# A change to a kernel

A Trainium2 kernel in Tile for eight cores. Each change is traced through the code before it is run; then its result is given, and at the end why.

## The inputs

From the reference program:

~~~python
kernel_name = 'mk_sandwich_d1_jaxref_r8_ee4014'
~~~

The reference program's inputs, by name, type and shape, before any split over the cores:

~~~text
L0_attn_x: bfloat16 [16, 256, 128]
L0_attn_Wq: bfloat16 [128, 128]
L0_attn_Wk: bfloat16 [128, 128]
L0_attn_Wv: bfloat16 [128, 128]
L0_ffn_ln1_g: bfloat16 [128]
L0_ffn_ln1_b: bfloat16 [128]
L0_ffn_ln2_g: bfloat16 [128]
L0_ffn_ln2_b: bfloat16 [128]
L0_ffn_mha_wq: bfloat16 [2, 128, 16, 8]
L0_ffn_mha_bq: bfloat16 [2, 16, 8]
L0_ffn_mha_wk: bfloat16 [2, 128, 16, 8]
L0_ffn_mha_bk: bfloat16 [2, 16, 8]
L0_ffn_mha_wv: bfloat16 [2, 128, 16, 8]
L0_ffn_mha_bv: bfloat16 [2, 16, 8]
L0_ffn_mha_wo: bfloat16 [2, 16, 8, 128]
L0_ffn_mha_bo: bfloat16 [2, 128]
L0_ffn_mha_rw: bfloat16 [128, 2]
L0_ffn_mha_rb: bfloat16 [2]
L0_ffn_ffn_rw: bfloat16 [128, 8]
L0_ffn_ffn_rb: bfloat16 [8]
L0_ffn_fw1: bfloat16 [8, 128, 256]
L0_ffn_fw2: bfloat16 [8, 256, 128]
~~~

## The kernel

This version passes the check below.

~~~python
import numpy as np
import ml_dtypes
import concourse.bass as bass
from concourse import mybir
F32 = mybir.dt.float32
BF16 = mybir.dt.bfloat16
U32 = mybir.dt.uint32
ACT = mybir.ActivationFunctionType
ALU = mybir.AluOpType
ALL = ("core_a", "core_b", "hbm")
NB = 2
SHIFT = 60.0
def input_shard_spec():
    return {"L0_attn_x": (ALL, None, None)}
def _consts():
    c = np.zeros((128, 132), np.float32)
    c[:, :128] = np.eye(128)
    p = np.arange(128)
    for j in range(4):
        c[:, 128 + j] = ((p % 32) // 8 == j)
    return c.astype(ml_dtypes.bfloat16)
def kernel(tc, ins, outs):
    nc = tc.nc
    out = outs[0]
    g_ = lambda n: ins["L0_ffn_" + n]
    const_d = nc.inline_tensor(_consts(), name="consts_tab")
    with tc.sbuf_pool(name="cst", bufs=1) as cst, \
         tc.sbuf_pool(name="wk", bufs=2) as wk, \
         tc.sbuf_pool(name="ex", bufs=3) as exq, \
         tc.psum_pool(name="ps", bufs=1) as ps:
        _n = [0]
        def T(pool, shape, dt, tag=None, **kw):
            _n[0] += 1
            if pool is cst:
                return pool.tile(shape, dt, name=f"{tag}_{_n[0]}", tag=tag, **kw)
            return pool.tile(shape, dt, name=f"{tag}_{_n[0]}", tag=tag, **kw)
        def P(shape, dt, tag="m"):
            _n[0] += 1
            return ps.tile(shape, dt, name=f"p{tag}_{_n[0]}", tag=tag, bufs={"m": 1, "c": 1, "s": 3}[tag])
        xs = []
        for b in range(NB):
            x = T(cst, [128, 2, 128], BF16, f"x{b}")
            nc.sync.dma_start(out=x[:], in_=ins["L0_attn_x"][b].rearrange("(p t) d -> p t d", t=2))
            xs.append(x)
        con = T(cst, [128, 132], BF16, "con")
        nc.scalar.dma_start(out=con[:], in_=const_d[:, :])
        ident = con[:, 0:128]
        msk = con[:, 128:132]
        w_a = []
        for n, eng in (("Wq", nc.scalar), ("Wk", nc.sync), ("Wv", nc.scalar)):
            w = T(cst, [128, 128], BF16, n)
            eng.dma_start(out=w[:], in_=ins["L0_attn_" + n][:, :])
            w_a.append(w)
        def load(name, shape, src, eng=nc.gpsimd, dt=BF16):
            t = T(cst, shape, dt, name)
            eng.dma_start(out=t[:], in_=src)
            return t
        col = lambda ap: ap.rearrange("(d o) -> d o", o=1)
        g1 = load("g1", [128, 1], col(g_("ln1_g")))
        b1 = load("b1", [128, 1], col(g_("ln1_b")))
        g2 = load("g2", [128, 1], col(g_("ln2_g")), nc.sync)
        b2 = load("b2", [128, 1], col(g_("ln2_b")), nc.sync)
        mwq = load("mwq", [128, 2, 128], g_("mha_wq").rearrange("m d h k -> d m (h k)"), nc.sync)
        mwk = load("mwk", [128, 2, 128], g_("mha_wk").rearrange("m d h k -> d m (h k)"), nc.sync)
        mwv = load("mwv", [128, 2, 128], g_("mha_wv").rearrange("m d h k -> d m (h k)"), nc.sync)
        mwo = load("mwo", [128, 2, 128], g_("mha_wo").rearrange("m h k d -> (h k) m d"), nc.sync)
        bq = load("bq", [128, 2], g_("mha_bq").rearrange("m h k -> (h k) m"), nc.sync)
        bv = load("bv", [128, 2], g_("mha_bv").rearrange("m h k -> (h k) m"), nc.sync)
        bo = load("bo", [1, 2, 128], g_("mha_bo").rearrange("(o m) d -> o m d", o=1), nc.sync)
        mrw = load("mrw", [128, 2], g_("mha_rw")[:, :], nc.sync)
        mrb = load("mrb", [1, 2], g_("mha_rb").rearrange("(o m) -> o m", o=1), nc.sync)
        frw = load("frw", [128, 8], g_("ffn_rw")[:, :], nc.sync)
        frb = load("frb", [1, 8], g_("ffn_rb").rearrange("(o m) -> o m", o=1), nc.sync)
        fw1 = load("fw1", [128, 8, 256], g_("fw1").rearrange("e d f -> d e f"), nc.sync)
        fw2 = load("fw2", [128, 8, 2, 128], g_("fw2").rearrange("e (c p) d -> p e c d", p=128), nc.sync)
        mhalf = T(cst, [128, 4], F32, "mhalf")
        nc.gpsimd.memset(mhalf[:], -0.5)
        ebase = T(cst, [128, 4], F32, "ebase")
        nc.gpsimd.memset(ebase[:], float(np.e))
        ones = T(cst, [1, 128], F32, "ones")
        nc.gpsimd.memset(ones[:], 1.0)
        vaug = []
        for b in range(NB):
            row = []
            for i in range(3):
                v = T(cst, [128, 2, 16, 9], BF16, f"vaug{b}{i}")
                nc.gpsimd.memset(v[:], 1.0)
                row.append(v)
            vaug.append(row)
        wT = []
        for i, w in enumerate(w_a):
            p = P([128, 128], BF16, "s")
            nc.tensor.transpose(p[:], w[:], ident)
            t = T(cst, [128, 128], BF16, f"wT{i}")
            nc.vector.tensor_copy(t[:], p[:])
            wT.append(t)
        frwf = T(cst, [128, 8], F32, "frwf")
        nc.vector.tensor_copy(frwf[:], frw[:])
        mrwf = T(cst, [128, 2], F32, "mrwf")
        nc.vector.tensor_copy(mrwf[:], mrw[:])
        rbf = T(cst, [1, 10], F32, "rbf")
        nc.vector.tensor_copy(rbf[:, 0:2], mrb[:])
        nc.vector.tensor_copy(rbf[:, 2:10], frb[:])
        def stats(src, tag):
            st = T(wk, [128, 2, 6], F32, tag + "st")
            mv = T(wk, [128, 2, 2], F32, tag + "mv")
            for t in range(2):
                nc.vector.bn_stats(st[:, t, :], src[:, t, :])
                nc.vector.bn_aggr(mv[:, t, :], st[:, t, :])
            return mv
        def rstd(mv, a, c, tag):
            r = T(wk, [128, 2], F32, tag + "r")
            nc.gpsimd.tensor_scalar(r[:], mv[:, :, 1], float(a), float(c), ALU.mult, ALU.add)
            r2 = T(wk, [128, 2], F32, tag + "r2")
            nc.gpsimd.tensor_tensor(r2[:], r[:], mhalf[:, 0:2], ALU.pow)
            return r2
        def norm(dst, src, mv, r, eng=None):
            eng = eng or nc.vector
            for t in range(2):
                eng.tensor_scalar(dst[:, t, :], src[:, t, :], mv[:, t, 0:1], r[:, t:t + 1], ALU.subtract, ALU.mult)
        def transpose2(src, tag, ptag):
            p = P([128, 2, 128], BF16, ptag)
            for t in range(2):
                nc.tensor.transpose(p[:, t, :], src[:, t, :], ident)
            return p
        def bc(ap, shape):
            return ap.to_broadcast(shape)
        def centered(zT, zsum, tag):
            zc = T(wk, [128, 256], BF16, tag + "zc")
            nc.vector.tensor_scalar(zc[:], zT[:], 256.0, zsum[:], ALU.mult, ALU.subtract)
            return zc
        def qk(zT, zc, wq, wkk, bqc, tag, ptag):
            pq = P([128, 256], F32, ptag)
            nc.tensor.matmul(pq[:], wq, zT[:], start=True, stop=True)
            qm = T(wk, [128, 4, 256], BF16, tag + "qm")
            q_b = pq[:].unsqueeze(1).to_broadcast([128, 4, 256])
            m_b = msk.unsqueeze(2).to_broadcast([128, 4, 256])
            if bqc is None:
                nc.vector.tensor_tensor(qm[:], q_b, m_b, ALU.mult)
            else:
                nc.vector.scalar_tensor_tensor(qm[:], q_b, bqc, m_b, ALU.add, ALU.mult)
            pk = P([128, 256], F32, ptag)
            nc.tensor.matmul(pk[:], wkk, zc[:], start=True, stop=True)
            kT = T(wk, [128, 256], BF16, tag + "kT")
            nc.vector.tensor_copy(kT[:], pk[:])
            return qm, kT
        def attention(qm, kT, va, scale):
            ctx = P([128, 2, 16, 9], F32, "c")
            for jp in range(2):
                e = T(exq, [128, 2, 2, 2, 2, 256], BF16, "e")
                for kt in range(2):
                    for gp in range(2):
                        s = P([128, 2, 512], F32, "s")
                        for gi in range(2):
                            g = 2 * gp + gi
                            nc.tensor.matmul(
                                s[:, gi, :],
                                kT[32 * g:32 * g + 32, kt * 128:(kt + 1) * 128],
                                qm[32 * g:32 * g + 32, 2 * jp:2 * jp + 2, :].rearrange("p a b -> p (a b)"),
                                start=True, stop=True)
                        nc.scalar.activation(
                            e[:, kt, gp].rearrange("p a b c -> p (a b c)"),
                            s[:].rearrange("p a b -> p (a b)"),
                            ACT.Exp, bias=-SHIFT, scale=float(scale))
                for gp in range(2):
                    for gi in range(2):
                        for jj in range(2):
                            h = 4 * (2 * gp + gi) + 2 * jp + jj
                            for qt in range(2):
                                for kt in range(2):
                                    nc.tensor.matmul(
                                        ctx[:, qt, h, :],
                                        e[:, kt, gp, gi, jj, qt * 128:(qt + 1) * 128],
                                        va[:, kt, h, :],
                                        start=(kt == 0), stop=(kt == 1))
            return ctx
        def ctx_norm(ctx, tag, dt):
            r = T(wk, [128, 2, 16], F32, tag + "rc")
            nc.vector.reciprocal(r[:], ctx[:, :, :, 8])
            o = T(wk, [128, 2, 128], dt, tag + "o")
            nc.vector.tensor_tensor(
                o[:].rearrange("p t (h k) -> p (t h) k", k=8),
                ctx[:].rearrange("p t h k -> p (t h) k")[:, :, 0:8],
                r[:].rearrange("p t h -> p (t h)").unsqueeze(2).to_broadcast([128, 32, 8]),
                ALU.mult)
            return o
        st = [dict() for _ in range(NB)]
        def prep1(b, ptag):
            S = st[b]
            tag = f"a{b}"
            mv = stats(xs[b], tag)
            r = rstd(mv, 1.0, 1e-5, tag)
            z = T(wk, [128, 2, 128], BF16, "z1")
            norm(z, xs[b], mv, r)
            pz = transpose2(z, tag, ptag)
            zT = T(wk, [128, 256], BF16, "z1T")
            zsum = T(wk, [128, 1], F32, "z1s")
            nc.vector.tensor_scalar(zT[:], pz[:].rearrange("p a b -> p (a b)"), 1.0, None, ALU.mult, ALU.add, accum_out=zsum[:])
            zc = centered(zT, zsum, "z1")
            S["qm"], S["kT"] = qk(zT, zc, wT[0][:], wT[1][:], None, "a1", ptag)
            pv = P([128, 2, 128], F32, ptag)
            for t in range(2):
                nc.tensor.matmul(pv[:, t, :], zT[:, t * 128:(t + 1) * 128], wT[2][:], start=True, stop=True)
            nc.vector.tensor_copy(vaug[b][0][:, :, :, 0:8].rearrange("p t h k -> p (t h) k"), pv[:].rearrange("p t (h k) -> p (t h) k", k=8))
        def attn1(b):
            S = st[b]
            S["ctx"] = attention(S["qm"], S["kT"], vaug[b][0], 1.0 / (256.0 * np.sqrt(128.0)))
        def post1(b, ptag):
            S = st[b]
            o = ctx_norm(S["ctx"], "a1", F32)
            mv = stats(o, "o1")
            r = rstd(mv, 1.0, 1e-5, "o1")
            o2 = T(wk, [128, 2, 128], F32, "o2")
            norm(o2, o, mv, r)
            x1 = T(wk, [128, 2, 128], F32, "x1")
            nc.vector.tensor_tensor(x1[:], o2[:], xs[b][:], ALU.add)
            S["x1"] = x1
            mv = stats(x1, "n1")
            r12 = rstd(mv, 1.0 + 1e-6, 1e-6 * 1e-5, "n1")
            t1 = T(wk, [128, 2, 128], BF16, "t1")
            norm(t1, x1, mv, r12)
            r1 = rstd(mv, 1.0, 1e-5, "y1")
            y = T(wk, [128, 2, 128], F32, "y")
            norm(y, x1, mv, r1, nc.gpsimd)
            S["y"] = y
            pz = transpose2(t1, "n1", ptag)
            nT = T(wk, [128, 256], BF16, "nT")
            ns = T(wk, [128, 1], F32, "ns")
            nc.vector.scalar_tensor_tensor(nT[:], pz[:].rearrange("p a b -> p (a b)"), g1[:], b1[:].to_broadcast([128, 256]), ALU.mult, ALU.add, accum_out=ns[:])
            zc = centered(nT, ns, "n1")
            S["nT"] = nT
            S["m"] = []
            for m in range(2):
                S["m"].append(qk(nT, zc, mwq[:, m, :], mwk[:, m, :], bq[:, m:m + 1], f"m{m}", ptag))
            pv = P([128, 2, 2, 128], F32, ptag)
            for t in range(2):
                nc.tensor.matmul(pv[:, t].rearrange("p a b -> p (a b)"), nT[:, t * 128:(t + 1) * 128], mwv[:].rearrange("p a b -> p (a b)"), start=True, stop=True)
            for m in range(2):
                nc.vector.tensor_copy(vaug[b][1 + m][:, :, :, 0:8], pv[:, :, m, :].rearrange("p t (h k) -> p t h k", k=8))
            nsb = T(wk, [128, 128], F32, "nsb")
            nc.vector.tensor_scalar(nsb[:], ns[:].to_broadcast([128, 128]), 1.0 / 256.0, None, ALU.mult)
            pl = P([128, 2], F32, ptag)
            nc.tensor.matmul(pl[:], nsb[:], mrwf[:], start=True, stop=False)
            nc.tensor.matmul(pl[:], ones[:], rbf[:, 0:2], start=False, stop=True)
            lg = T(wk, [128, 2], F32, "lg")
            nc.vector.tensor_copy(lg[:], pl[:])
            mx = T(wk, [128, 1], F32, "mx")
            nc.vector.tensor_reduce(mx[:], lg[:], mybir.AxisListType.X, ALU.max)
            nc.vector.tensor_scalar(lg[:], lg[:], mx[:], None, ALU.subtract)
            pe = T(wk, [128, 2], F32, "pe")
            nc.gpsimd.tensor_tensor(pe[:], ebase[:, 0:2], lg[:], ALU.pow)
            sm = T(wk, [128, 1], F32, "sm")
            nc.vector.tensor_reduce(sm[:], pe[:], mybir.AxisListType.X, ALU.add)
            rs = T(wk, [128, 1], F32, "rs")
            nc.vector.reciprocal(rs[:], sm[:])
            pm = T(wk, [128, 2], F32, "pm")
            nc.vector.tensor_scalar(pm[:], pe[:], rs[:], None, ALU.mult)
            S["wo"] = []
            for m in range(2):
                w = T(wk, [128, 128], BF16, f"wop{m}")
                nc.gpsimd.tensor_scalar(w[:], mwo[:, m, :], pm[:, m:m + 1], None, ALU.mult)
                S["wo"].append(w)
            pc = P([1, 128], F32, ptag)
            for m in range(2):
                nc.tensor.matmul(pc[:], bv[:, m:m + 1], S["wo"][m][:], start=(m == 0), stop=(m == 1))
            cr = T(wk, [1, 128], F32, "cr")
            nc.vector.scalar_tensor_tensor(cr[:], bo[:, 0, :], pm[0:1, 0:1], pc[:], ALU.mult, ALU.add)
            cr2 = T(wk, [1, 128], F32, "cr2")
            nc.vector.scalar_tensor_tensor(cr2[:], bo[:, 1, :], pm[0:1, 1:2], cr[:], ALU.mult, ALU.add)
            S["cr"] = cr2
        def attn2(b, m, ptag):
            S = st[b]
            qm, kT = S["m"][m]
            ctx = attention(qm, kT, vaug[b][1 + m], 1.0 / (256.0 * np.sqrt(8.0)))
            o = ctx_norm(ctx, f"m{m}", BF16)
            p = transpose2(o, "c", ptag)
            cT = T(wk, [128, 2, 128], BF16, f"cT{m}")
            nc.vector.tensor_copy(cT[:], p[:])
            S[f"cT{m}"] = cT
        def post2(b, ptag):
            S = st[b]
            po = P([128, 2, 128], F32, ptag)
            for t in range(2):
                nc.tensor.matmul(po[:, t, :], S["cT0"][:, t, :], S["wo"][0][:], start=True, stop=False)
                nc.tensor.matmul(po[:, t, :], ones[:], S["cr"][:], start=False, stop=False)
                nc.tensor.matmul(po[:, t, :], S["cT1"][:, t, :], S["wo"][1][:], start=False, stop=True)
            x2 = T(wk, [128, 2, 128], F32, "x2")
            nc.vector.tensor_tensor(x2[:], po[:], S["y"][:], ALU.add)
            S["x2"] = x2
            mv = stats(x2, "n2")
            r = rstd(mv, 1.0, 1e-6, "n2")
            t2 = T(wk, [128, 2, 128], BF16, "t2")
            norm(t2, x2, mv, r)
            pz = transpose2(t2, "n2", ptag)
            nT = T(wk, [128, 256], BF16, "n2T")
            ns = T(wk, [128, 1], F32, "ns2")
            nc.vector.scalar_tensor_tensor(nT[:], pz[:].rearrange("p a b -> p (a b)"), g2[:], b2[:].to_broadcast([128, 256]), ALU.mult, ALU.add, accum_out=ns[:])
            nsb = T(wk, [128, 128], F32, "nsb2")
            nc.vector.tensor_scalar(nsb[:], ns[:].to_broadcast([128, 128]), 1.0 / 256.0, None, ALU.mult)
            pl = P([128, 8], F32, ptag)
            nc.tensor.matmul(pl[:], nsb[:], frwf[:], start=True, stop=False)
            nc.tensor.matmul(pl[:], ones[:], rbf[:, 2:10], start=False, stop=True)
            lg = T(wk, [128, 8], F32, "lg2")
            nc.vector.tensor_copy(lg[:], pl[:])
            m8 = T(wk, [128, 8], F32, "m8")
            nc.vector.max(m8[:], lg[:])
            i8 = T(wk, [128, 8], U32, "i8")
            nc.vector.max_index(i8[:], m8[:], lg[:])
            d = T(wk, [128, 1], F32, "d")
            nc.vector.tensor_tensor(d[:], m8[:, 1:2], m8[:, 0:1], ALU.subtract)
            e2 = T(wk, [128, 1], F32, "e2")
            nc.gpsimd.tensor_tensor(e2[:], ebase[:, 0:1], d[:], ALU.pow)
            p1 = T(wk, [128, 2], F32, "p1")
            nc.vector.tensor_scalar(p1[:, 1:2], e2[:], 1.0, None, ALU.add)
            nc.vector.reciprocal(p1[:, 0:1], p1[:, 1:2])
            nc.vector.tensor_tensor(p1[:, 1:2], p1[:, 0:1], e2[:], ALU.mult)
            ev = [nc.tensor.value_load(i8[0:1, k:k + 1], min_val=0, max_val=7) for k in range(2)]
            acc = x2
            for k in range(2):
                ph = P([128, 2, 256], F32, "s")
                for c in range(2):
                    nc.tensor.matmul(ph[:, c, :], fw1[:, bass.ds(ev[k], 1), c * 128:(c + 1) * 128].rearrange("p a b -> p (a b)"), nT[:], start=True, stop=True)
                h = T(wk, [128, 2, 256], BF16, f"h{k}")
                nc.scalar.activation(h[:].rearrange("p a b -> p (a b)"), ph[:].rearrange("p a b -> p (a b)"), ACT.Gelu)
                pe = P([128, 2, 128], F32, "s")
                for t in range(2):
                    for c in range(2):
                        nc.tensor.matmul(pe[:, t, :], h[:, c, t * 128:(t + 1) * 128], fw2[:, bass.ds(ev[k], 1), c, :].rearrange("p a b -> p (a b)"), start=(c == 0), stop=(c == 1))
                f = T(wk, [128, 2, 128], F32, f"f{k}")
                nc.vector.scalar_tensor_tensor(f[:].rearrange("p a b -> p (a b)"), pe[:].rearrange("p a b -> p (a b)"), p1[:, k:k + 1], acc[:].rearrange("p a b -> p (a b)"), ALU.mult, ALU.add)
                acc = f
            mv = stats(acc, "fo")
            r = rstd(mv, 1.0, 1e-5, "fo")
            ln = T(wk, [128, 2, 128], F32, "lnf")
            norm(ln, acc, mv, r)
            res = T(wk, [128, 256], BF16, f"res{b}")
            nc.vector.tensor_tensor(res[:], ln[:].rearrange("p a b -> p (a b)"), S["x1"][:].rearrange("p a b -> p (a b)"), ALU.add)
            S["res"] = res
        prep1(0, "s")
        attn1(0)
        prep1(1, "s")
        attn1(1)
        post1(0, "m")
        attn2(0, 0, "m")
        post1(1, "m")
        attn2(0, 1, "m")
        attn2(1, 0, "m")
        attn2(1, 1, "m")
        every = [T(cst, [128, 8, 256], BF16, f"every{b}") for b in range(NB)]
        with tc.collective(replica_groups=[list(range(8))], shared_outs=[e[:] for e in every], sems=NB) as cc:
            for b in range(NB):
                post2(b, "m")
                cc.remote_dma_broadcast_einops(every[b][:], st[b]["res"][:], remote_sem=cc.sems[b], repeat="R p f -> S p R f")
            for b in range(NB):
                cc.wait_inc(cc.sems[b], 16, acquire=[every[b][:]])
        for b in range(NB):
            nc.sync.dma_start(out=out.rearrange("(r b) (p t) d -> b p r (t d)", b=NB, t=2)[b], in_=every[b][:])
~~~

## The check

Each version is built for the chip and then run in the instruction-level simulator with its race detector on. The run must end, and the outputs must be finite and agree with the reference within bounds. A version can fail by a data race, a semaphore race, a deadlock, NaN or inf, wrong values, a read of memory that it has not written, or a refusal by the build. The simulator fills memory that was never written with NaN and refuses most reads of bytes that still belong to an earlier tile. Tile gives a tile its slot at its first write; tiles of one tag take their slots in the order in which the code first writes them, while other ready work may be reordered; a deadlock over slots is found when the kernel is built. The race detector takes semaphore waits and drains, with what follows from them, as order. Queue order serves between TensorE's matmuls and transposes, except in the row-tile case below; on another engine it does not order a compute instruction's write after an earlier compute instruction's read, whatever the distance. It also counts as data races, when nothing orders them, two engines on one PSUM bank and 32-partition quadrant, reads included; two matmuls from different row tiles of one tiling mode into one bank and quadrant; and two Pool instructions in which different Q7 cores both read or both write the same 16 partitions, the cores being counted from each operand's start partition. A wait on an engine's compute instruction covers its earlier compute instructions. Most reads of SBUF or PSUM bytes last written under another tensor's name are refused, padding included.

## Change 1, to the kernel above

~~~diff
--- before.py
+++ after.py
@@ -37,113 +37,138 @@
         def P(shape, dt, tag="m"):
             _n[0] += 1
             return ps.tile(shape, dt, name=f"p{tag}_{_n[0]}", tag=tag, bufs={"m": 1, "c": 1, "s": 3}[tag])
-        xs = []
-        for b in range(NB):
-            x = T(cst, [128, 2, 128], BF16, f"x{b}")
-            nc.sync.dma_start(out=x[:], in_=ins["L0_attn_x"][b].rearrange("(p t) d -> p t d", t=2))
-            xs.append(x)
-        con = T(cst, [128, 132], BF16, "con")
-        nc.scalar.dma_start(out=con[:], in_=const_d[:, :])
-        ident = con[:, 0:128]
-        msk = con[:, 128:132]
-        w_a = []
-        for n, eng in (("Wq", nc.scalar), ("Wk", nc.sync), ("Wv", nc.scalar)):
-            w = T(cst, [128, 128], BF16, n)
-            eng.dma_start(out=w[:], in_=ins["L0_attn_" + n][:, :])
-            w_a.append(w)
-        def load(name, shape, src, eng=nc.gpsimd, dt=BF16):
+        def load(name, shape, src, eng=nc.sync, dt=BF16):
             t = T(cst, shape, dt, name)
             eng.dma_start(out=t[:], in_=src)
             return t
+        xv = [ins["L0_attn_x"][b].rearrange("(p t) d -> p t d", t=2) for b in range(NB)]
+        xs = [None, None]
+        xs[0] = load("x0", [128, 2, 128], xv[0])
+        con = load("con", [128, 132], const_d[:, :], nc.scalar)
+        w_a = [None] * 3
+        w_a[0] = load("Wq", [128, 128], ins["L0_attn_Wq"][:, :])
+        w_a[1] = load("Wk", [128, 128], ins["L0_attn_Wk"][:, :], nc.scalar)
+        xs[1] = load("x1_", [128, 2, 128], xv[1])
+        w_a[2] = load("Wv", [128, 128], ins["L0_attn_Wv"][:, :], nc.scalar)
+        ident = con[:, 0:128]
+        msk = con[:, 128:132]
         col = lambda ap: ap.rearrange("(d o) -> d o", o=1)
         g1 = load("g1", [128, 1], col(g_("ln1_g")))
         b1 = load("b1", [128, 1], col(g_("ln1_b")))
-        g2 = load("g2", [128, 1], col(g_("ln2_g")), nc.sync)
-        b2 = load("b2", [128, 1], col(g_("ln2_b")), nc.sync)
-        mwq = load("mwq", [128, 2, 128], g_("mha_wq").rearrange("m d h k -> d m (h k)"), nc.sync)
-        mwk = load("mwk", [128, 2, 128], g_("mha_wk").rearrange("m d h k -> d m (h k)"), nc.sync)
-        mwv = load("mwv", [128, 2, 128], g_("mha_wv").rearrange("m d h k -> d m (h k)"), nc.sync)
-        mwo = load("mwo", [128, 2, 128], g_("mha_wo").rearrange("m h k d -> (h k) m d"), nc.sync)
-        bq = load("bq", [128, 2], g_("mha_bq").rearrange("m h k -> (h k) m"), nc.sync)
-        bv = load("bv", [128, 2], g_("mha_bv").rearrange("m h k -> (h k) m"), nc.sync)
-        bo = load("bo", [1, 2, 128], g_("mha_bo").rearrange("(o m) d -> o m d", o=1), nc.sync)
-        mrw = load("mrw", [128, 2], g_("mha_rw")[:, :], nc.sync)
-        mrb = load("mrb", [1, 2], g_("mha_rb").rearrange("(o m) -> o m", o=1), nc.sync)
-        frw = load("frw", [128, 8], g_("ffn_rw")[:, :], nc.sync)
-        frb = load("frb", [1, 8], g_("ffn_rb").rearrange("(o m) -> o m", o=1), nc.sync)
-        fw1 = load("fw1", [128, 8, 256], g_("fw1").rearrange("e d f -> d e f"), nc.sync)
-        fw2 = load("fw2", [128, 8, 2, 128], g_("fw2").rearrange("e (c p) d -> p e c d", p=128), nc.sync)
+        mwq = load("mwq", [128, 2, 128], g_("mha_wq").rearrange("m d h k -> d m (h k)"))
+        mwk = load("mwk", [128, 2, 128], g_("mha_wk").rearrange("m d h k -> d m (h k)"))
+        bq = load("bq", [128, 2], g_("mha_bq").rearrange("m h k -> (h k) m"))
+        mwv = load("mwv", [128, 2, 128], g_("mha_wv").rearrange("m d h k -> d m (h k)"))
+        mwo = load("mwo", [128, 2, 128], g_("mha_wo").rearrange("m h k d -> (h k) m d"))
+        bv = load("bv", [128, 2], g_("mha_bv").rearrange("m h k -> (h k) m"))
+        bo = load("bo", [1, 2, 128], g_("mha_bo").rearrange("(o m) d -> o m d", o=1))
+        mrw = load("mrw", [128, 2], g_("mha_rw")[:, :])
+        mrb = load("mrb", [1, 2], g_("mha_rb").rearrange("(o m) -> o m", o=1))
+        g2 = load("g2", [128, 1], col(g_("ln2_g")))
+        b2 = load("b2", [128, 1], col(g_("ln2_b")))
+        frw = load("frw", [128, 8], g_("ffn_rw")[:, :])
+        frb = load("frb", [1, 8], g_("ffn_rb").rearrange("(o m) -> o m", o=1))
+        fw1 = load("fw1", [128, 8, 256], g_("fw1").rearrange("e d f -> d e f"))
+        fw2 = load("fw2", [128, 8, 2, 128], g_("fw2").rearrange("e (c p) d -> p e c d", p=128))
         mhalf = T(cst, [128, 4], F32, "mhalf")
         nc.gpsimd.memset(mhalf[:], -0.5)
         ebase = T(cst, [128, 4], F32, "ebase")
-        nc.gpsimd.memset(ebase[:], float(np.e))
         ones = T(cst, [1, 128], F32, "ones")
-        nc.gpsimd.memset(ones[:], 1.0)
-        vaug = []
-        for b in range(NB):
-            row = []
-            for i in range(3):
-                v = T(cst, [128, 2, 16, 9], BF16, f"vaug{b}{i}")
-                nc.gpsimd.memset(v[:], 1.0)
-                row.append(v)
-            vaug.append(row)
+        onec = T(cst, [128, 1], BF16, "onec")
+        rall = T(cst, [128, 6, 2, 16], F32, "rall")
+        identf = T(cst, [128, 128], F32, "identf")
+        vaug = [[T(cst, [128, 2, 16, 9], BF16, f"vaug{b}{i}") for i in range(3)] for b in range(NB)]
         wT = []
-        for i, w in enumerate(w_a):
-            p = P([128, 128], BF16, "s")
-            nc.tensor.transpose(p[:], w[:], ident)
-            t = T(cst, [128, 128], BF16, f"wT{i}")
-            nc.vector.tensor_copy(t[:], p[:])
-            wT.append(t)
-        frwf = T(cst, [128, 8], F32, "frwf")
-        nc.vector.tensor_copy(frwf[:], frw[:])
-        mrwf = T(cst, [128, 2], F32, "mrwf")
-        nc.vector.tensor_copy(mrwf[:], mrw[:])
-        rbf = T(cst, [1, 10], F32, "rbf")
-        nc.vector.tensor_copy(rbf[:, 0:2], mrb[:])
-        nc.vector.tensor_copy(rbf[:, 2:10], frb[:])
+        def setup_wT():
+            for i, w in enumerate(w_a):
+                p = P([128, 128], BF16, "s")
+                nc.tensor.transpose(p[:], w[:], ident)
+                t = T(cst, [128, 128], BF16, f"wT{i}")
+                nc.scalar.copy(t[:], p[:])
+                wT.append(t)
+        def setup_memsets():
+            for b in range(NB):
+                for i in range(3):
+                    nc.gpsimd.memset(vaug[b][i][:, :, :, 8:9], 1.0)
+            nc.gpsimd.memset(ebase[:], float(np.e))
+            nc.gpsimd.memset(ones[:], 1.0)
+            nc.gpsimd.memset(onec[:], 1.0)
+        K = {}
+        def setup_late():
+            nc.gpsimd.tensor_copy(identf[:], ident)
+            K["mrw"] = T(cst, [128, 2], F32, "mrwf")
+            nc.vector.tensor_scalar(K["mrw"][:], mrw[:], 1.0 / 256.0, None, ALU.mult)
+            K["mrb"] = T(cst, [1, 2], F32, "mrbf")
+            nc.vector.tensor_copy(K["mrb"][:], mrb[:])
+            K["frw"] = T(cst, [128, 8], F32, "frwf")
+            g2f = T(cst, [128, 2], F32, "g2f")
+            nc.vector.tensor_copy(g2f[:, 0:1], g2[:])
+            nc.vector.tensor_copy(g2f[:, 1:2], b2[:])
+            nc.vector.tensor_scalar(K["frw"][:], frw[:], g2f[:, 0:1], 1.0 / 256.0, ALU.mult, ALU.mult)
+            pb = P([1, 8], F32, "m")
+            nc.tensor.matmul(pb[:], b2[:], frw[:], start=True, stop=True)
+            K["frb"] = T(cst, [1, 8], F32, "frbf")
+            nc.vector.tensor_tensor(K["frb"][:], pb[:], frb[:], ALU.add)
         def stats(src, tag):
             st = T(wk, [128, 2, 6], F32, tag + "st")
             mv = T(wk, [128, 2, 2], F32, tag + "mv")
             for t in range(2):
                 nc.vector.bn_stats(st[:, t, :], src[:, t, :])
+            for t in range(2):
                 nc.vector.bn_aggr(mv[:, t, :], st[:, t, :])
             return mv
+        def power(src, tag):
+            r2 = T(wk, [128, 2], F32, tag + "r2")
+            nc.gpsimd.tensor_tensor(r2[:], src[:], mhalf[:, 0:2], ALU.pow)
+            return r2
         def rstd(mv, a, c, tag):
             r = T(wk, [128, 2], F32, tag + "r")
             nc.gpsimd.tensor_scalar(r[:], mv[:, :, 1], float(a), float(c), ALU.mult, ALU.add)
-            r2 = T(wk, [128, 2], F32, tag + "r2")
-            nc.gpsimd.tensor_tensor(r2[:], r[:], mhalf[:, 0:2], ALU.pow)
-            return r2
-        def norm(dst, src, mv, r, eng=None):
+            return power(r, tag)
+        def norm(dst, src, mean, r, eng=None):
             eng = eng or nc.vector
             for t in range(2):
-                eng.tensor_scalar(dst[:, t, :], src[:, t, :], mv[:, t, 0:1], r[:, t:t + 1], ALU.subtract, ALU.mult)
+                eng.tensor_scalar(dst[:, t, :], src[:, t, :], mean[:, t, 0:1], r[:, t:t + 1], ALU.subtract, ALU.mult)
         def transpose2(src, tag, ptag):
             p = P([128, 2, 128], BF16, ptag)
             for t in range(2):
                 nc.tensor.transpose(p[:, t, :], src[:, t, :], ident)
             return p
-        def bc(ap, shape):
-            return ap.to_broadcast(shape)
-        def centered(zT, zsum, tag):
-            zc = T(wk, [128, 256], BF16, tag + "zc")
-            nc.vector.tensor_scalar(zc[:], zT[:], 256.0, zsum[:], ALU.mult, ALU.subtract)
-            return zc
-        def qk(zT, zc, wq, wkk, bqc, tag, ptag):
+        def flat(t):
+            return t[:].rearrange("p a b -> p (a b)")
+        def qk(zT, zsb, wq, wkk, bqc, tag, ptag, pool):
             pq = P([128, 256], F32, ptag)
             nc.tensor.matmul(pq[:], wq, zT[:], start=True, stop=True)
-            qm = T(wk, [128, 4, 256], BF16, tag + "qm")
-            q_b = pq[:].unsqueeze(1).to_broadcast([128, 4, 256])
-            m_b = msk.unsqueeze(2).to_broadcast([128, 4, 256])
-            if bqc is None:
-                nc.vector.tensor_tensor(qm[:], q_b, m_b, ALU.mult)
-            else:
-                nc.vector.scalar_tensor_tensor(qm[:], q_b, bqc, m_b, ALU.add, ALU.mult)
-            pk = P([128, 256], F32, ptag)
-            nc.tensor.matmul(pk[:], wkk, zc[:], start=True, stop=True)
+            pk = P([128, 257], F32, ptag)
+            nc.tensor.matmul(pk[:, 0:256], wkk, zT[:], start=True, stop=True)
+            nc.tensor.matmul(pk[:, 256:257], wkk, zsb[:], start=True, stop=True)
+            qm = [T(wk, [128, 2, 256], BF16, f"{tag}qm{jp}") for jp in range(2)]
             kT = T(wk, [128, 256], BF16, tag + "kT")
-            nc.vector.tensor_copy(kT[:], pk[:])
+            kb = T(wk, [128, 1], F32, tag + "kb")
+            def do_k():
+                nc.vector.tensor_copy(kb[:], pk[:, 256:257])
+                nc.vector.tensor_scalar(kT[:], pk[:, 0:256], 256.0, kb[:], ALU.mult, ALU.subtract)
+            if pool:
+                qT = T(wk, [128, 256], BF16, tag + "qT")
+                if bqc is None:
+                    nc.vector.tensor_copy(qT[:], pq[:])
+                else:
+                    nc.vector.tensor_scalar(qT[:], pq[:], bqc, None, ALU.add)
+                do_k()
+            for jp in range(2):
+                m_b = msk[:, 2 * jp:2 * jp + 2].unsqueeze(2).to_broadcast([128, 2, 256])
+                if pool:
+                    nc.gpsimd.tensor_tensor(qm[jp][:], qT[:].unsqueeze(1).to_broadcast([128, 2, 256]), m_b, ALU.mult)
+                else:
+                    q_b = pq[:].unsqueeze(1).to_broadcast([128, 2, 256])
+                    if bqc is None:
+                        nc.vector.tensor_tensor(qm[jp][:], q_b, m_b, ALU.mult)
+                    else:
+                        nc.vector.scalar_tensor_tensor(qm[jp][:], q_b, bqc, m_b, ALU.add, ALU.mult)
+                    if jp == 0:
+                        do_k()
             return qm, kT
+        last = {}
         def attention(qm, kT, va, scale):
             ctx = P([128, 2, 16, 9], F32, "c")
             for jp in range(2):
@@ -156,9 +181,9 @@
                             nc.tensor.matmul(
                                 s[:, gi, :],
                                 kT[32 * g:32 * g + 32, kt * 128:(kt + 1) * 128],
-                                qm[32 * g:32 * g + 32, 2 * jp:2 * jp + 2, :].rearrange("p a b -> p (a b)"),
+                                qm[jp][32 * g:32 * g + 32].rearrange("p a b -> p (a b)"),
                                 start=True, stop=True)
-                        nc.scalar.activation(
+                        last["exp"] = nc.scalar.activation(
                             e[:, kt, gp].rearrange("p a b c -> p (a b c)"),
                             s[:].rearrange("p a b -> p (a b)"),
                             ACT.Exp, bias=-SHIFT, scale=float(scale))
@@ -174,83 +199,111 @@
                                         va[:, kt, h, :],
                                         start=(kt == 0), stop=(kt == 1))
             return ctx
-        def ctx_norm(ctx, tag, dt):
-            r = T(wk, [128, 2, 16], F32, tag + "rc")
-            nc.vector.reciprocal(r[:], ctx[:, :, :, 8])
+        def ctx_norm(ctx, i, tag, dt):
+            r = rall[:, i]
+            nc.vector.reciprocal(r, ctx[:, :, :, 8])
             o = T(wk, [128, 2, 128], dt, tag + "o")
             nc.vector.tensor_tensor(
                 o[:].rearrange("p t (h k) -> p (t h) k", k=8),
                 ctx[:].rearrange("p t h k -> p (t h) k")[:, :, 0:8],
-                r[:].rearrange("p t h -> p (t h)").unsqueeze(2).to_broadcast([128, 32, 8]),
+                r.rearrange("p t h -> p (t h)").unsqueeze(2).to_broadcast([128, 32, 8]),
                 ALU.mult)
             return o
         st = [dict() for _ in range(NB)]
-        def prep1(b, ptag):
-            S = st[b]
-            tag = f"a{b}"
-            mv = stats(xs[b], tag)
-            r = rstd(mv, 1.0, 1e-5, tag)
+        def prep1a(b):
+            S = st[b]
+            S["mvx"] = stats(xs[b], f"a{b}")
+            S["rx"] = rstd(S["mvx"], 1.0, 1e-5, f"a{b}")
+        def prep1b(b, ptag, pool):
+            S = st[b]
             z = T(wk, [128, 2, 128], BF16, "z1")
-            norm(z, xs[b], mv, r)
-            pz = transpose2(z, tag, ptag)
+            norm(z, xs[b], S["mvx"], S["rx"])
+            pz = transpose2(z, "z1", ptag)
             zT = T(wk, [128, 256], BF16, "z1T")
-            zsum = T(wk, [128, 1], F32, "z1s")
-            nc.vector.tensor_scalar(zT[:], pz[:].rearrange("p a b -> p (a b)"), 1.0, None, ALU.mult, ALU.add, accum_out=zsum[:])
-            zc = centered(zT, zsum, "z1")
-            S["qm"], S["kT"] = qk(zT, zc, wT[0][:], wT[1][:], None, "a1", ptag)
+            zsum = T(wk, [128, 1], BF16, "z1s")
+            nc.vector.tensor_scalar(zT[:], flat(pz), 1.0, None, ALU.mult, ALU.add, accum_out=zsum[:])
+            S["qm"], S["kT"] = qk(zT, zsum, wT[0][:], wT[1][:], None, "a1", ptag, pool)
+            S["zT"] = zT
+        def prep1c(b, ptag):
+            S = st[b]
             pv = P([128, 2, 128], F32, ptag)
             for t in range(2):
-                nc.tensor.matmul(pv[:, t, :], zT[:, t * 128:(t + 1) * 128], wT[2][:], start=True, stop=True)
+                nc.tensor.matmul(pv[:, t, :], S["zT"][:, t * 128:(t + 1) * 128], wT[2][:], start=True, stop=True)
             nc.vector.tensor_copy(vaug[b][0][:, :, :, 0:8].rearrange("p t h k -> p (t h) k"), pv[:].rearrange("p t (h k) -> p (t h) k", k=8))
         def attn1(b):
             S = st[b]
             S["ctx"] = attention(S["qm"], S["kT"], vaug[b][0], 1.0 / (256.0 * np.sqrt(128.0)))
-        def post1(b, ptag):
-            S = st[b]
-            o = ctx_norm(S["ctx"], "a1", F32)
+        E1, E2 = 1e-5, 1e-6
+        def post1(b, ptag, pool0):
+            S = st[b]
+            mvx = S["mvx"]
+            o = ctx_norm(S["ctx"], 3 * b, "a1", F32)
             mv = stats(o, "o1")
-            r = rstd(mv, 1.0, 1e-5, "o1")
-            o2 = T(wk, [128, 2, 128], F32, "o2")
-            norm(o2, o, mv, r)
+            ro = rstd(mv, 1.0, E1, "o1")
+            cv = T(wk, [128, 2], F32, "cv")
+            jk = T(wk, [128, 128], F32, "jk")
+            od = T(wk, [128, 2, 128], F32, "od")
+            for t in range(2):
+                nc.vector.scalar_tensor_tensor(jk[:], xs[b][:, t, :], mvx[:, t, 0:1], o[:, t, :], ALU.subtract, ALU.mult, accum_out=cv[:, t:t + 1])
+            cv2 = T(wk, [128, 2], F32, "cv2")
+            nc.vector.tensor_scalar(cv2[:], cv[:], 2.0 * (1.0 + E2) / 128.0, None, ALU.mult)
+            vo2 = T(wk, [128, 2], F32, "vo2")
+            nc.vector.tensor_scalar(vo2[:], mv[:, :, 1], 1.0 + E2, None, ALU.mult)
+            vx2 = T(wk, [128, 2], F32, "vx2")
+            nc.vector.tensor_scalar(vx2[:], mvx[:, :, 1], 1.0 + E2, E1 * E2, ALU.mult, ALU.add)
+            for t in range(2):
+                nc.vector.tensor_scalar(od[:, t, :], o[:, t, :], mv[:, t, 0:1], None, ALU.subtract)
+            w1 = T(wk, [128, 2], F32, "w1")
+            w2 = T(wk, [128, 2], F32, "w2")
+            nc.vector.tensor_tensor(w1[:], vo2[:], ro[:], ALU.mult)
+            nc.vector.tensor_tensor(w1[:], w1[:], cv2[:], ALU.add)
+            nc.vector.tensor_tensor(w1[:], w1[:], ro[:], ALU.mult)
+            nc.vector.tensor_tensor(w2[:], w1[:], vx2[:], ALU.add)
+            r12 = power(w2, "n1")
             x1 = T(wk, [128, 2, 128], F32, "x1")
-            nc.vector.tensor_tensor(x1[:], o2[:], xs[b][:], ALU.add)
+            for t in range(2):
+                nc.vector.scalar_tensor_tensor(x1[:, t, :], od[:, t, :], ro[:, t:t + 1], xs[b][:, t, :], ALU.mult, ALU.add)
             S["x1"] = x1
-            mv = stats(x1, "n1")
-            r12 = rstd(mv, 1.0 + 1e-6, 1e-6 * 1e-5, "n1")
             t1 = T(wk, [128, 2, 128], BF16, "t1")
-            norm(t1, x1, mv, r12)
-            r1 = rstd(mv, 1.0, 1e-5, "y1")
-            y = T(wk, [128, 2, 128], F32, "y")
-            norm(y, x1, mv, r1, nc.gpsimd)
-            S["y"] = y
+            norm(t1, x1, mvx, r12)
             pz = transpose2(t1, "n1", ptag)
             nT = T(wk, [128, 256], BF16, "nT")
-            ns = T(wk, [128, 1], F32, "ns")
-            nc.vector.scalar_tensor_tensor(nT[:], pz[:].rearrange("p a b -> p (a b)"), g1[:], b1[:].to_broadcast([128, 256]), ALU.mult, ALU.add, accum_out=ns[:])
-            zc = centered(nT, ns, "n1")
+            ns = T(wk, [128, 1], BF16, "ns")
+            nc.vector.scalar_tensor_tensor(nT[:], flat(pz), g1[:], b1[:].to_broadcast([128, 256]), ALU.mult, ALU.add, accum_out=ns[:])
             S["nT"] = nT
-            S["m"] = []
-            for m in range(2):
-                S["m"].append(qk(nT, zc, mwq[:, m, :], mwk[:, m, :], bq[:, m:m + 1], f"m{m}", ptag))
+            S["ns"] = ns
+            S["w2"] = w2
+            S["m"] = [None, None]
+            S["m"][0] = qk(nT, ns, mwq[:, 0, :], mwk[:, 0, :], bq[:, 0:1], "m0", ptag, pool0)
+        def post1b(b, ptag):
+            S = st[b]
+            nT, ns, w2 = S["nT"], S["ns"], S["w2"]
             pv = P([128, 2, 2, 128], F32, ptag)
             for t in range(2):
                 nc.tensor.matmul(pv[:, t].rearrange("p a b -> p (a b)"), nT[:, t * 128:(t + 1) * 128], mwv[:].rearrange("p a b -> p (a b)"), start=True, stop=True)
             for m in range(2):
                 nc.vector.tensor_copy(vaug[b][1 + m][:, :, :, 0:8], pv[:, :, m, :].rearrange("p t (h k) -> p t h k", k=8))
-            nsb = T(wk, [128, 128], F32, "nsb")
-            nc.vector.tensor_scalar(nsb[:], ns[:].to_broadcast([128, 128]), 1.0 / 256.0, None, ALU.mult)
+            S["m"][1] = qk(nT, ns, mwq[:, 1, :], mwk[:, 1, :], bq[:, 1:2], "m1", ptag, True)
+            r = T(wk, [128, 2], F32, "y1r")
+            nc.gpsimd.tensor_scalar(r[:], w2[:], 1.0 / (1.0 + E2), E1 - E1 * E2 / (1.0 + E2), ALU.mult, ALU.add)
+            r1 = power(r, "y1")
+            y = T(wk, [128, 2, 128], F32, "y")
+            norm(y, S["x1"], S["mvx"], r1, nc.gpsimd)
+            S["y"] = y
+            nsf = T(wk, [128, 128], F32, "nsf")
+            nc.vector.tensor_copy(nsf[:], ns[:].to_broadcast([128, 128]))
             pl = P([128, 2], F32, ptag)
-            nc.tensor.matmul(pl[:], nsb[:], mrwf[:], start=True, stop=False)
-            nc.tensor.matmul(pl[:], ones[:], rbf[:, 0:2], start=False, stop=True)
+            nc.tensor.matmul(pl[:], nsf[:], K["mrw"][:], start=True, stop=False)
+            nc.tensor.matmul(pl[:], ones[:], K["mrb"][:], start=False, stop=True)
             lg = T(wk, [128, 2], F32, "lg")
             nc.vector.tensor_copy(lg[:], pl[:])
             mx = T(wk, [128, 1], F32, "mx")
-            nc.vector.tensor_reduce(mx[:], lg[:], mybir.AxisListType.X, ALU.max)
+            nc.vector.tensor_tensor(mx[:], lg[:, 0:1], lg[:, 1:2], ALU.max)
             nc.vector.tensor_scalar(lg[:], lg[:], mx[:], None, ALU.subtract)
             pe = T(wk, [128, 2], F32, "pe")
             nc.gpsimd.tensor_tensor(pe[:], ebase[:, 0:2], lg[:], ALU.pow)
             sm = T(wk, [128, 1], F32, "sm")
-            nc.vector.tensor_reduce(sm[:], pe[:], mybir.AxisListType.X, ALU.add)
+            nc.vector.tensor_tensor(sm[:], pe[:, 0:1], pe[:, 1:2], ALU.add)
             rs = T(wk, [128, 1], F32, "rs")
             nc.vector.reciprocal(rs[:], sm[:])
             pm = T(wk, [128, 2], F32, "pm")
@@ -272,85 +325,118 @@
             S = st[b]
             qm, kT = S["m"][m]
             ctx = attention(qm, kT, vaug[b][1 + m], 1.0 / (256.0 * np.sqrt(8.0)))
-            o = ctx_norm(ctx, f"m{m}", BF16)
+            o = ctx_norm(ctx, 3 * b + 1 + m, f"m{m}", BF16)
             p = transpose2(o, "c", ptag)
             cT = T(wk, [128, 2, 128], BF16, f"cT{m}")
             nc.vector.tensor_copy(cT[:], p[:])
             S[f"cT{m}"] = cT
-        def post2(b, ptag):
+        def post2a(b, ptag):
             S = st[b]
             po = P([128, 2, 128], F32, ptag)
-            for t in range(2):
-                nc.tensor.matmul(po[:, t, :], S["cT0"][:, t, :], S["wo"][0][:], start=True, stop=False)
+            nc.tensor.matmul(flat(po), identf[:], flat(S["y"]), start=True, stop=False)
+            for t in range(2):
                 nc.tensor.matmul(po[:, t, :], ones[:], S["cr"][:], start=False, stop=False)
-                nc.tensor.matmul(po[:, t, :], S["cT1"][:, t, :], S["wo"][1][:], start=False, stop=True)
+                nc.tensor.matmul(po[:, t, :], S["cT0"][:, t, :], S["wo"][0][:], start=False, stop=False)
+            for t in range(2):
+                nc.tensor.matmul(po[:, t, :], S["cT1"][:, t, :], S["wo"][1][:], start=False, stop=(t == 1))
+            mv = stats(po, "n2")
+            r = rstd(mv, 1.0, 1e-6, "n2")
             x2 = T(wk, [128, 2, 128], F32, "x2")
-            nc.vector.tensor_tensor(x2[:], po[:], S["y"][:], ALU.add)
+            nc.vector.tensor_copy(flat(x2), flat(po))
             S["x2"] = x2
-            mv = stats(x2, "n2")
-            r = rstd(mv, 1.0, 1e-6, "n2")
             t2 = T(wk, [128, 2, 128], BF16, "t2")
             norm(t2, x2, mv, r)
+            pss = P([128, 1], F32, ptag)
+            for t in range(2):
+                nc.tensor.matmul(pss[:], t2[:, t, :], onec[:], start=(t == 0), stop=(t == 1))
+            ss = T(wk, [128, 1], F32, "ss")
+            nc.vector.tensor_copy(ss[:], pss[:])
             pz = transpose2(t2, "n2", ptag)
+            pl = P([1, 8], F32, ptag)
+            nc.tensor.matmul(pl[:], ss[:], K["frw"][:], start=True, stop=True)
             nT = T(wk, [128, 256], BF16, "n2T")
-            ns = T(wk, [128, 1], F32, "ns2")
-            nc.vector.scalar_tensor_tensor(nT[:], pz[:].rearrange("p a b -> p (a b)"), g2[:], b2[:].to_broadcast([128, 256]), ALU.mult, ALU.add, accum_out=ns[:])
-            nsb = T(wk, [128, 128], F32, "nsb2")
-            nc.vector.tensor_scalar(nsb[:], ns[:].to_broadcast([128, 128]), 1.0 / 256.0, None, ALU.mult)
-            pl = P([128, 8], F32, ptag)
-            nc.tensor.matmul(pl[:], nsb[:], frwf[:], start=True, stop=False)
-            nc.tensor.matmul(pl[:], ones[:], rbf[:, 2:10], start=False, stop=True)
-            lg = T(wk, [128, 8], F32, "lg2")
-            nc.vector.tensor_copy(lg[:], pl[:])
-            m8 = T(wk, [128, 8], F32, "m8")
+            nc.vector.tensor_scalar(nT[:], flat(pz), g2[:], b2[:], ALU.mult, ALU.add)
+            S["n2T"] = nT
+            lg = T(wk, [1, 8], F32, "lg2")
+            nc.vector.tensor_tensor(lg[:], pl[:], K["frb"][:], ALU.add)
+            m8 = T(wk, [1, 8], F32, "m8")
             nc.vector.max(m8[:], lg[:])
-            i8 = T(wk, [128, 8], U32, "i8")
+            i8 = T(wk, [1, 8], U32, "i8")
             nc.vector.max_index(i8[:], m8[:], lg[:])
-            d = T(wk, [128, 1], F32, "d")
+            d = T(wk, [1, 1], F32, "d")
             nc.vector.tensor_tensor(d[:], m8[:, 1:2], m8[:, 0:1], ALU.subtract)
-            e2 = T(wk, [128, 1], F32, "e2")
-            nc.gpsimd.tensor_tensor(e2[:], ebase[:, 0:1], d[:], ALU.pow)
-            p1 = T(wk, [128, 2], F32, "p1")
-            nc.vector.tensor_scalar(p1[:, 1:2], e2[:], 1.0, None, ALU.add)
-            nc.vector.reciprocal(p1[:, 0:1], p1[:, 1:2])
+            e2 = T(wk, [1, 1], F32, "e2")
+            nc.gpsimd.tensor_tensor(e2[:], ebase[0:1, 0:1], d[:], ALU.pow)
+            p1 = T(wk, [1, 2], F32, "p1")
+            sm = T(wk, [1, 1], F32, "sm2")
+            nc.vector.tensor_scalar(sm[:], e2[:], 1.0, None, ALU.add)
+            nc.vector.reciprocal(p1[:, 0:1], sm[:])
             nc.vector.tensor_tensor(p1[:, 1:2], p1[:, 0:1], e2[:], ALU.mult)
+            S["p1"] = p1
+            S["i8"] = i8
+        def post2b(b, ptag):
+            S = st[b]
+            i8 = S["i8"]
             ev = [nc.tensor.value_load(i8[0:1, k:k + 1], min_val=0, max_val=7) for k in range(2)]
-            acc = x2
+            dv = [nc.vector.value_load(i8[0:1, k:k + 1], min_val=0, max_val=7) for k in range(2)]
+            pp = P([128, 2], F32, "m")
+            nc.tensor.matmul(pp[:], ones[:], S["p1"][:], start=True, stop=True)
+            pb = T(wk, [128, 2], F32, "pb")
+            nc.vector.tensor_copy(pb[:], pp[:])
+            pf = P([128, 2, 128], F32, "s")
+            nc.tensor.matmul(flat(pf), identf[:], flat(S["x2"]), start=True, stop=False)
+            hs, w2s = [], []
             for k in range(2):
                 ph = P([128, 2, 256], F32, "s")
                 for c in range(2):
-                    nc.tensor.matmul(ph[:, c, :], fw1[:, bass.ds(ev[k], 1), c * 128:(c + 1) * 128].rearrange("p a b -> p (a b)"), nT[:], start=True, stop=True)
+                    nc.tensor.matmul(ph[:, c, :], fw1[:, bass.ds(ev[k], 1), c * 128:(c + 1) * 128].rearrange("p a b -> p (a b)"), S["n2T"][:], start=True, stop=True)
                 h = T(wk, [128, 2, 256], BF16, f"h{k}")
-                nc.scalar.activation(h[:].rearrange("p a b -> p (a b)"), ph[:].rearrange("p a b -> p (a b)"), ACT.Gelu)
-                pe = P([128, 2, 128], F32, "s")
+                gl = nc.scalar.activation(flat(h), flat(ph), ACT.Gelu)
+                tc.add_manual_dep(gl.ins, last["exp"].ins.name, mybir.DependencyInfo(mybir.DependencyClass.NoSync, mybir.DependencyReason.DATA), reason="one table switch")
+                hs.append(h)
+                w = T(wk, [128, 2, 128], BF16, f"fw2s{k}")
+                nc.vector.tensor_scalar(w[:].rearrange("p a b -> p (a b)"), fw2[:, bass.ds(dv[k], 1)].rearrange("p e a b -> p (e a b)"), pb[:, k:k + 1], None, ALU.mult)
+                w2s.append(w)
+            for k in range(2):
                 for t in range(2):
                     for c in range(2):
-                        nc.tensor.matmul(pe[:, t, :], h[:, c, t * 128:(t + 1) * 128], fw2[:, bass.ds(ev[k], 1), c, :].rearrange("p a b -> p (a b)"), start=(c == 0), stop=(c == 1))
-                f = T(wk, [128, 2, 128], F32, f"f{k}")
-                nc.vector.scalar_tensor_tensor(f[:].rearrange("p a b -> p (a b)"), pe[:].rearrange("p a b -> p (a b)"), p1[:, k:k + 1], acc[:].rearrange("p a b -> p (a b)"), ALU.mult, ALU.add)
-                acc = f
-            mv = stats(acc, "fo")
+                        nc.tensor.matmul(pf[:, t, :], hs[k][:, c, t * 128:(t + 1) * 128], w2s[k][:, c, :], start=False, stop=(k == 1 and t == 1 and c == 1))
+            mv = stats(pf, "fo")
             r = rstd(mv, 1.0, 1e-5, "fo")
-            ln = T(wk, [128, 2, 128], F32, "lnf")
-            norm(ln, acc, mv, r)
-            res = T(wk, [128, 256], BF16, f"res{b}")
-            nc.vector.tensor_tensor(res[:], ln[:].rearrange("p a b -> p (a b)"), S["x1"][:].rearrange("p a b -> p (a b)"), ALU.add)
+            fd = T(wk, [128, 2, 128], F32, "fd")
+            for t in range(2):
+                nc.vector.tensor_scalar(fd[:, t, :], pf[:, t, :], mv[:, t, 0:1], None, ALU.subtract)
+            res = T(wk, [128, 2, 128], BF16, f"res{b}")
+            for t in range(2):
+                nc.vector.scalar_tensor_tensor(res[:, t, :], fd[:, t, :], r[:, t:t + 1], S["x1"][:, t, :], ALU.mult, ALU.add)
             S["res"] = res
-        prep1(0, "s")
+        prep1a(0)
+        setup_wT()
+        prep1b(0, "s", False)
+        prep1c(0, "s")
+        setup_memsets()
         attn1(0)
-        prep1(1, "s")
+        prep1a(1)
+        prep1b(1, "m", True)
+        prep1c(1, "m")
         attn1(1)
-        post1(0, "m")
+        post1(0, "m", False)
+        setup_late()
         attn2(0, 0, "m")
-        post1(1, "m")
+        post1b(0, "m")
+        post1(1, "m", True)
         attn2(0, 1, "m")
+        post1b(1, "m")
         attn2(1, 0, "m")
+        post2a(0, "m")
         attn2(1, 1, "m")
         every = [T(cst, [128, 8, 256], BF16, f"every{b}") for b in range(NB)]
         with tc.collective(replica_groups=[list(range(8))], shared_outs=[e[:] for e in every], sems=NB) as cc:
             for b in range(NB):
-                post2(b, "m")
-                cc.remote_dma_broadcast_einops(every[b][:], st[b]["res"][:], remote_sem=cc.sems[b], repeat="R p f -> S p R f")
+                if b:
+                    post2a(b, "m")
+                post2b(b, "m")
+                cc.remote_dma_broadcast_einops(every[b][:], flat(st[b]["res"]), remote_sem=cc.sems[b], repeat="R p f -> S p R f")
             for b in range(NB):
                 cc.wait_inc(cc.sems[b], 16, acquire=[every[b][:]])
         for b in range(NB):
~~~

### Trace

1. The hunks in order.
- Loads: `load` now defaults to `nc.sync`; x, con and Wq/Wk/Wv go through it in a new order. The second shard has tag `"x1_"`.
- Setup: `onec`, `rall` and `identf` are new in `cst`. `vaug` tiles are created without a full memset; `setup_memsets` writes only column 8. `setup_wT` and `setup_late` become functions.
- The loop of `stats` is split and `power` is split out of `rstd`; `norm` takes a mean source.
- `qk`: pk becomes [128, 257], qm becomes two tiles, and there is a Pool variant.
- `attention` records `last["exp"]`. `ctx_norm` uses slices of `rall`.
- `prep1` becomes a/b/c; `zsum` is BF16 with tag "z1s".
- `post1` is rewritten algebraically and split into `post1` and `post1b`; `ns` is BF16.
- `post2` is split into `post2a` and `post2b`, with residuals added through `identf` in PSUM, one-row routing, and fw2 scaled by the gate.
- The driver order is new.

2. Setup names. `mhalf` is still memset where it was. `ebase`, `ones` and `onec` are written in `setup_memsets()`, called before `attn1(0)`; their first readers are in `post1b` and `post2a`. `identf` is written in `setup_late()`, ahead of `post2a(0, "m")`. `wT` is filled by `setup_wT()` before `prep1b(0, "s", False)`. All these writers precede their readers in code.

3. PSUM space. "s" is [128, 2, 512] F32, two banks times three slots; "c" is 1152 bytes, one bank; "m" is one bank. The total stays at eight banks. pk is 257 * 4 = 1028 bytes and fits one bank.

4. Does the second `start=True` in pk harm the first product? `nc.tensor.matmul(pk[:, 256:257], wkk, zsb[:], start=True, stop=True)` clears the bank's bits but not its data, as the Trainium skill's PSUM page states. The first group is complete and nothing is added to it later, so columns 0:256 survive.

5. Does the single "m" slot deadlock in `qk`? In `post1(0, "m", False)` pq takes the slot and pk must wait for its release. The readers of pq are the two qm instructions. The second stands after `do_k()` in code, and `do_k` needs pk. But qm[1] depends only on pq, bq and msk, so it is ready work and can be moved ahead of `do_k`. No cycle of data exists. With `pool` set, only the qT instruction reads pq, and it comes before `do_k`. In `post2a`, pl needs pz's slot, and pz's last reader is the nT instruction, which does not need pl. That closes as well.

6. Is a BF16 `accum_out` legal? `zsum = T(wk, [128, 1], BF16, "z1s")` receives `accum_out=zsum[:]` from an add, where the passing code had F32; `ns` likewise. The Trainium skill says DVE computes in FP32 and puts no such limit on the accumulator's output dtype, other than an int32 rejection. A builder check on low-precision accumulation could refuse it; the printed lines do not decide this. Numerically, a rounded sum shifts every key alike, which softmax removes.

7. The algebra of `post1`. x1 is od * ro + x, and od has zero mean, so the mean of x1 is that of x. The variance is vo*ro^2 + 2*ro*cov + vx; w1 goes (vo2*ro + cv2)*ro, then vx2 is added. The factors 1 + E2 and E1*E2 match the old `rstd(mv, 1.0 + 1e-6, 1e-6 * 1e-5, "n1")`. In `post1b`, w2/(1+E2) + E1 - E1*E2/(1+E2) is the variance plus E1. This agrees, given that `accum_out` of the product instruction sums.

8. Who writes `vaug` before each read? The removed line was `nc.gpsimd.memset(v[:], 1.0)`, which covered all 9 columns of each of the six tiles. The new one is `nc.gpsimd.memset(vaug[b][i][:, :, :, 8:9], 1.0)`. Columns 0:8 now rest wholly on the value copies.
- vaug[0][0]: `prep1c(0, "s")` is before `attn1(0)`. Written.
- vaug[1][0]: `prep1c(1, "m")` is before `attn1(1)`. Written.
- vaug[0][1]: the copy `nc.vector.tensor_copy(vaug[b][1 + m][:, :, :, 0:8], ...)` is now in `post1b`.

9. The driver by hand for that copy: `post1(0, "m", False)`, `setup_late()`, `attn2(0, 0, "m")`, `post1b(0, "m")`. `attn2(0, 0)` calls `attention(qm, kT, vaug[b][1 + m], ...)` with b = 0 and m = 0, so it reads vaug[0][1]. Its context matmul takes `va[:, kt, h, :]`, all nine columns. First trip: h = 0, kt = 0, columns 0:8 of that head. The only earlier writer of the tile is the memset of column 8.

10. Can scheduling put the copy first? Dependencies are taken from the traced accesses. At trace time the read in `attn2(0, 0)` precedes the write in `post1b(0)`, so the pair is a write after a read: the copy is held until the matmuls have read. Reordering can only preserve that direction. Nor does a slot supply data: `vaug` tiles are in `cst` with their own tags and bufs=1, so those bytes have no earlier writer in the kernel. The matmuls read memory that was never written, NaN in the simulator, on every schedule.

11. The other attentions. vaug[0][2] is written in `post1b(0)` before `attn2(0, 1)`. vaug[1][1] and vaug[1][2] are written in `post1b(1)` before `attn2(1, 0)` and `attn2(1, 1)`. Only the one call is out of place. `S["m"][1]` is also set in `post1b`, and each `attn2(b, 1)` follows it.

12. `post2a`/`post2b`. po starts over all 256 columns with `identf` and then accumulates; reads wait for all writers, and the missing stop on half 0 has no hardware effect. frw is scaled by g2/256 and frb gains b2·frw, so the router logits agree. pf holds one "s" slot and two ph tiles take the others: three in all. The manual dependency ties each Gelu to the last Exp, which does not need a Gelu.

13. Weighing: the unwritten read of vaug[0][1] in `attn2(0, 0)` is certain once the kernel runs. A build refusal over the BF16 accumulator outputs would come earlier but is only possible. The NaN that would follow in the context is the consequence of the same read. The forecast is a read of never-written memory.

Verdict before the run: it reads memory that it has not written, or goes out of bounds (chance of passing: 3 in 100).

### Result

The version read memory that it had not written, or went out of bounds.

~~~text
concourse.bass_interp.WorkerFailure: Worker process crashed during simulation: 1 (exit code 1), 2 (exit code 1), 3 (exit code 1), 4 (exit code 1), 5 (exit code 1), 6 (exit code 1), 7 (exit code 1), 8 (exit code 1)
Worker 1 raised RuntimeError: Attempt to read data for sbuf tensor vaug01_31_160 (id: 36) accessed memory that's partially uninitialized
(The other workers' errors are in this exception's `raised`, and on stderr.)
~~~

## Trying a fix

Steps 8 to 10 found this fault. The message's `vaug01_31_160` is the tile with tag `vaug01`, that is `vaug[0][1]`, "partially uninitialized" because only column 8 was set. A repair can trace `post1b(0, "m")` before `attn2(0, 0, "m")`; the narrow memset can stay.

~~~diff
--- before.py
+++ after.py
@@ -423,6 +423,6 @@
         post1(0, "m", False)
         setup_late()
+        post1b(0, "m")
         attn2(0, 0, "m")
-        post1b(0, "m")
         post1(1, "m", True)
         attn2(0, 1, "m")
~~~

The value copy now precedes the context matmuls in code, so they wait for columns 0:8. `post1b(0)` needs only results of `post1(0)` and `setup_late`, both earlier, so the single "m" slot closes no cycle, and no space total changes. The risk is in the BF16 sums' effect on the values and in code that may not have run yet: the open accumulation group in `po`, the one-row routing and the gate-scaled `fw2`. A pass is likely. Chance of passing: 80 in 100.

The patched version passed the check.

The run confirms the order of the two calls as the fault and shows no second one; the patched version was not run on a chip. It cures the fault, giving up only the place of `attn2(0, 0, "m")` ahead of `post1b(0, "m")` in code. Moving just the `pv` lines to the end of `post1` would be another place. The forecast's "needs only results of `post1(0)` and `setup_late`" is false: `post1b(0)` also reads `S["mvx"]`, `ones` and `ebase`, all written earlier.

## Why change 1 failed

The rule comes from the check's statement: a version can fail by a read of memory that it has not written, as the context matmuls' read is here. Dependencies follow the order in which the code traces accesses, so a copy that stands later in code is a write after that read and cannot supply it. Before the change, `nc.gpsimd.memset(v[:], 1.0)` filled each whole tile, and the value copies stood in `post1`, ahead of each `attn2` call on them.

On a chip (not run) the matmuls would multiply whatever bytes SBUF held in those columns, and the copy would overwrite them too late, so the attention result would be wrong; the code settles that.

The trace in hindsight. The deciding steps 8 to 10 hold, and the message bears them out. Step 6 is incomplete: the rounded `ns` also feeds the mixture logits through `nsf`, where the softmax over keys does not remove the rounding; the patched version keeps those lines and stays within the bounds. The failing run already shows that the build accepted the BF16 accumulator outputs, which step 6 left undecided. Step 11, which found only the one call out of place, fits a repair that moves one call past another and changes nothing else.

To carry over. When a change narrows a whole-tile memset to part of the tile, or moves the write of the rest, list for each tile its reads in the driver's order and check that every column a read takes is written earlier in code order.
